# Cross-attention with residual, then a gated feed-forward with zero-point and scale weights

A Trainium2 kernel in raw Bass, and a series of changes to it. Each change is traced through the code, then its result is given.

The kernel normalises 128-row tiles of x, each holding two batches of 64 rows, and attends to ctx with eight heads per batch; the residual result is normalised again and fed to a gated feed-forward. A prologue takes the first four tiles through attention. After it, a loop over `PLACES` interleaves the feed-forward matmuls of one group of four tiles with the attention bursts of the next. TensorE writes eight PSUM banks, ScalarE and VectorE evacuate them, and GpSimd takes the reciprocal square roots, the softmax weighting and parts of the elementwise work. Ordering between engines is by explicit semaphores, mostly one count per tile or per step, and the PSUM banks are shared between phases under those counts.

## The inputs

The reference program's inputs, by name, type and shape:

~~~text
x: float32 [32, 64, 512]
ctx_4096: float32 [32, 64, 512]
L0_xattn_Wq: float32 [64, 64]
L0_xattn_bq: float32 [64]
L0_xattn_Wk: float32 [64, 64]
L0_xattn_bk: float32 [64]
L0_xattn_Wv: float32 [64, 64]
L0_xattn_bv: float32 [64]
L0_xattn_Wo: float32 [64, 64]
L0_xattn_bo: float32 [64]
L0_ffn_gate_w: int32 [512, 1792]
L0_ffn_gate_z: int32 [4, 1792]
L0_ffn_gate_s: float32 [4, 1792]
L0_ffn_up_w: int32 [512, 1792]
L0_ffn_up_z: int32 [4, 1792]
L0_ffn_up_s: float32 [4, 1792]
L0_ffn_down_w: int32 [1792, 512]
L0_ffn_down_z: int32 [14, 512]
L0_ffn_down_s: float32 [14, 512]
~~~

## The kernel

This version passes the check below. Parts that the changes do not touch are left out, as marked.

~~~python
from contextlib import ExitStack
import concourse.bass as bass
from concourse import mybir
F32 = mybir.dt.float32
F32R = mybir.dt.float32r
I32 = mybir.dt.int32
ALU = mybir.AluOpType
ACT = mybir.ActivationFunctionType
AX_X = mybir.AxisListType.X
P = 128
EPS = 1e-5
def xattn_ffn(nc, x, ctx, Wq, bq, Wk, bk, Wv, bv, Wo, bo,
              gate_w, gate_z, gate_s, up_w, up_z, up_s, down_w, down_z, down_s, out):
    B, D, L = x.shape
    Lh = 64
    NC = L // P
    NT = B * D // P
    I = gate_w.shape[1]
    NG = L // P
    NI = I // P
    CT = 4
    NCH = NT // CT
    CR = CT * P
    NS = NCH * NI
    SCALE = 1.0 / Lh ** 0.5
    assert 2 * D == P and L == 512 and CT == NC == NG and NI % 2 == 0 and down_w.shape == (I, L)
    PRE = CT
    def step_at(q):
        n, r = (2 * (q // 8), q % 8) if q % 2 == 0 else (2 * ((q - 3) // 8) + 1, (q - 3) % 8)
        return (n, r // 2) if 0 <= n < NS else None
    def down_at(q):
        return divmod(q - LATE, NC) if 0 <= q - LATE < NC * NS else None
    LATE = 11
    PLACES = 4 * NS + LATE
    PER = 4 * NI
    burst_after = {1: ("SV", PRE)}
    norm1_at = [{} for _ in range(4)]
    norm2_at = [{} for _ in range(4)]
    x_after, y_add, swap_after, take_after = {}, {}, {}, {}
    for c in range(NCH - 1):
        q0, t0 = PER * c, CT * (c + 1)
        for (kind, j), q in zip((("QK", 1), ("M", 0), ("SV", 1), ("QK", 2), ("MA", 1), ("SV", 2), ("QK", 3), ("MA", 2),
                                 ("SV", 3), ("QK", 4), ("MA", 3), ("A", 3), ("SV", 4)),
                                (6, 9, 12, 16, 20, 23, 27, 31, 33, 38, 42, 46, 51) if c == 0 else
                                (1, 5, 7, 11, 17, 19, 25, 28, 30, 35, 38, 40, 43)):
            if t0 + j < NT:
                burst_after[q0 + q] = (kind, t0 + j)
        for j, at in enumerate(((0, 4, 4, 4), (8, 9, 9, 12), (17, 19, 20, 25), (29, 30, 35, 35)) if c == 0 else
                               ((-7, -3, -2, -2), (1, 4, 5, 5), (3, 5, 6, 16), (28, 30, 30, 31))):
            if t0 + 1 + j < NT:
                for table, q in zip(norm1_at, at):
                    table[PER * c + q] = t0 + 1 + j
        for j, at in enumerate(((21, 25, 26, 26), (33, 33, 39, 44), (43, 43, 44, 46), (47, 48, 48, 52)) if c == 0 else
                               ((19, 19, 22, 22), (29, 30, 31, 33), (39, 40, 42, 44), (43, 45, 46, 48))):
            for table, q in zip(norm2_at, at):
                table[PER * c + q] = t0 + j
        for j, q in enumerate((29, 46, 52, 53)):
            if c == 0 or j == CT - 1:
                x_after[PER * c + q] = t0 + j
        if c:
            for j, (q, q_take) in enumerate(((25, 31), (36, 42), (46, 52))):
                swap_after[PER * c + q] = ("X", t0 + j)
                take_after[PER * c + q_take] = t0 + j
    for c in range(1, NCH):
        for i, (q, q_add) in enumerate(((14, 19), (18, 24), (22, 29), (30, 38))):
            swap_after[PER * c + q] = ("Y", CT * (c - 1) + i)
            y_add[PER * c + q_add] = CT * (c - 1) + i
    swaps = [swap_after[q] for q in sorted(swap_after)]
    swap_no = {u: k for k, u in enumerate(swaps)}
    xs = [t for kind, t in swaps if kind == "X"]
    def home(kind, t):
        if kind == "X":
            return xs.index(t) % 2
        return (NT - 2, NT - 1)[t % 2] if t < CT else (2, 3)[t % 2]
    qk_after = {q: t for q, (kind, t) in burst_after.items() if kind == "QK"}
    sv_after = {q: t for q, (kind, t) in burst_after.items() if kind == "SV"}
    mix_after = {q: t for q, (kind, t) in burst_after.items() if kind in ("M", "MA")}
    res_after = {q: t - (kind == "MA") for q, (kind, t) in burst_after.items() if kind in ("A", "MA")}
    burst_seq = [burst_after[q] for q in sorted(burst_after)]
    before = {k: p for p, k in zip([("A", PRE - 1)] + burst_seq, burst_seq)}
    ring = [("X", t) for t in range(PRE)]
    for q in range(PLACES):
        if down_at(q):
            n, b = down_at(q)
            ring.append(("D", n, b))
            if n == NS - 1 and b >= 1:
                ring.append(("YB", b - 1))
        if q in x_after:
            ring.append(("X", x_after[q]))
    ring.append(("YB", NC - 1))
    slot = {u: i for i, u in enumerate(ring)}
    wide = slot["D", *down_at(PER * (NCH - 1))]
    wide += (2 - wide) % 4
    NB = NI // 2
    add_after = {0: 4, 1: 5, 4: 6, 7: 7, 12: 8, 21: 9, 28: 10, 31: 11, 37: 12, 38: 13}
    sub_after = {q: divmod(k, 2) for k, q in enumerate((2, 4, 15, 16, 19, 23, 31, 32, 35, 41, 42, 45, 49, 51))}
    with ExitStack() as keep:
        def sem(name):
            return keep.enter_context(nc.semaphore(name))
        def sb(name, shape, dt=F32, stack=keep):
            return stack.enter_context(nc.sbuf_tensor(name, shape, dt))
        x_sb = sb("x_sb", [P, NT, L])
        xT = sb("xT", [P, 2, 2, NG, CR], F32R)
        wgu = sb("wgu", [P, 2, NG, I], F32R)
        with ExitStack() as s1:
# ... lines 106 to 114 left out
        hr = sb("hr", [P, 2, 2, CR], F32R)
        with ExitStack() as s4:
            sg = sb("sg", [P, 2, NG, NI], F32, s4)
            ab = sb("ab", [P, 2, NG, NI], F32, s4)
            sp_ = sb("sp_", [P, 2, NG, NI], F32, s4)
            fl = sb("fl", [P, 2, NI], F32, s4)
            big = sb("big", [P, 2, 2, NI], F32, s4)
        t_sb = sb("t_sb", [P, 2, CR])
        u_sb = sb("u_sb", [P, CR])
        ctx_sb = sb("ctx_sb", [P, 2, L])
        xn = sb("xn", [P, 2, L])
        xn2 = sb("xn2", [P, 2, L])
        wraw = xn2[0:D, 0, 0:4 * D].rearrange("o (m i) -> o m i", m=4)
        s_raw = xn2[:, 1, 0:2 * P].rearrange("r (a p) -> r a p", a=2)
        b_row = xn2[:, 1, 2 * P:2 * P + 4 * D].rearrange("a (m o) -> a m o", m=4)
        b_hi, b_two, pick_r = (xT[:, 1, 0, 0, i * P:(i + 1) * P] for i in range(3))
        pick, ones = (xn2[:, 0, i * P:(i + 1) * P] for i in (2, 3))
        qkT = sb("qkT", [P, 2, 2 * NC * D])
        v_sb = sb("v_sb", [P, 2, 2, 4 * Lh])
        e_sb = sb("e_sb", [P, 2, 2, NC, D])
        aT = sb("aT", [P, 2, 4 * D])
        ident = sb("ident", [P, P])
        wqk = sb("wqk", [P, 2, 2 * D])
        wT = sb("wT", [P, 2, D])
        warm = sb("warm", [P, 1])
        bqk = sb("bqk", [P, 2, D])
# ... lines 141 to 152 left out
        z_out = nc.dram_tensor("z_out", [2, NG * I], F32)
        swap_d = nc.dram_tensor("swap_d", [len(swaps), 4, 32, 4, P], F32)
        banks = keep.enter_context(nc.psum_tensor("banks", [P, 8, 512], F32))
        G_BANK, U_BANK, RING_BANK = (0, 2), (1, 3), 4
# ... lines 157 to 160 left out
        s_ctx = [sem(f"s_ctx{i}") for i in range(2)]
        s_wgu = [sem(f"s_wgu{k}") for k in range(2 * NB)]
        s_zgu = [sem(f"s_zgu{k}") for k in range(2 * NB)]
        s_wd = [sem(f"s_wd{i}") for i in range(NB)]
        s_zd = [sem(f"s_zd{i}") for i in range(2)]
        s_zraw, s_zneg, s_zout, s_dif = sem("s_zraw"), sem("s_zneg"), sem("s_zout"), sem("s_dif")
        s_tr, s_tr2, s_trs, s_wT, s_prep, s_scl, s_low, s_inv, s_brow, s_bqk = (
            sem(n) for n in ("s_tr", "s_tr2", "s_trs", "s_wT", "s_prep", "s_scl", "s_low", "s_inv", "s_brow", "s_bqk"))
        s_st = [sem(f"s_st{m}") for m in range(2)]
        s_ag = [sem(f"s_ag{m}") for m in range(2)]
        s_ve = [sem(f"s_ve{m}") for m in range(2)]
        s_rs = [sem(f"s_rs{m}") for m in range(2)]
        s_nm = [sem(f"s_nm{m}") for m in range(2)]
        s_xn, s_xnp, s_xn2, s_xn2p, s_pr = (sem(n) for n in ("s_xn", "s_xnp", "s_xn2", "s_xn2p", "s_pr"))
        s_bQK, s_bS, s_bV, s_bM, s_bA = (sem(n) for n in ("s_bQK", "s_bS", "s_bV", "s_bM", "s_bA"))
        s_qk, s_qka, s_two, s_mx, s_sub, s_exp, s_sum, s_ri, s_p = (
            sem(n) for n in ("s_qk", "s_qka", "s_two", "s_mx", "s_sub", "s_exp", "s_sum", "s_ri", "s_p"))
        s_v, s_aT, s_x1 = sem("s_v"), sem("s_aT"), sem("s_x1")
        s_full, s_free, s_xhi = sem("s_full"), sem("s_free"), sem("s_xhi")
        s_swap, s_swo, s_xsw, s_ysw, s_xlo, s_yadd = (
            sem(n) for n in ("s_swap", "s_swo", "s_xsw", "s_ysw", "s_xlo", "s_yadd"))
        s_st4 = [sem(f"s_st4_{t}") for t in range(CT)]
        s_G = [sem(f"s_G{i}") for i in range(2)]
        s_U = [sem(f"s_U{i}") for i in range(2)]
        s_Gs = [sem(f"s_Gs{i}") for i in range(2)]
        s_Us = [sem(f"s_Us{i}") for i in range(2)]
        s_tanh, s_gt, s_uf, s_h, s_hi, s_lo = (
            sem(n) for n in ("s_tanh", "s_gt", "s_uf", "s_h", "s_hi", "s_lo"))
        s_lastn, s_lastX, s_lasthi, s_lastlo = (sem(n) for n in ("s_lastn", "s_lastX", "s_lasthi", "s_lastlo"))
        s_out = sem("s_out")
        def tiles(a):
            return a.rearrange("b d l -> (b d) l").rearrange("(t p) l -> p t l", p=P)
        xf, cf, of = tiles(x), tiles(ctx), tiles(out)
        def normed(t):
            return t % 2 if t < 2 * CT else 0
        def ctx_of(t):
            return ctx_pre[:, t, :] if t < PRE else ctx_sb[:, t % 2, :]
        def wait_ctx(eng, t):
            if t < PRE:
                eng.wait_ge(s_ctxp[t], 16)
            else:
                eng.wait_ge(s_ctx[t % 2], 16 * ((t - PRE) // 2 + 1))
        def wait_qk(eng, t):
            eng.wait_ge(s_qk, t + 1 if t <= PRE else PRE + 1 + 2 * (t - PRE))
            eng.wait_ge(s_qka, min(t, PRE) + 1)
        def pair(kind, t):
            if kind == "QK":
                return 0 if t < PRE else 2 if t == PRE else 6
            if kind == "V":
                return 6 if t >= PRE else 4 if t < PRE - 1 else 2
            return 2 if t < PRE and kind == "S" else 6
        def landed(kind, t, to):
            return x_sb[:, home(kind, t), :].rearrange(to, l=4, j=32)
        def blocks(bank):
            return banks[:, bank, :].rearrange("p (c r) -> p c r", c=NC)
        def unit_bank(u):
            if slot[u] < PRE:
                return RING_BANK + (slot[u] == PRE - 2)
            return RING_BANK + slot[u] % (2 if slot[u] < wide else 4)
        def freed_for(u):
            s = slot[u]
            if s < PRE:
                return (0, 1, 0)[s]
            return s - 1 if s < wide else min(s - 1, wide) if s < wide + 4 else s - 3
        def gu_piece(k):
            i, m = divmod(k, 2)
            return wgu[:, m, :, 2 * i * P:(2 * i + 2) * P]
        def flat(a):
            return a[:, :, :, :].rearrange("p m g t -> p (m g t)")
        block = keep.enter_context(nc.Block())
        @block.sync
        def _(sync):
            def load_x(t):
                sync.dma_start(x_sb[:, t, :], xf[:, t, :]).then_inc(s_x[t], 16)
            def load_ctx(t):
                if t < PRE:
                    sync.dma_start(ctx_pre[:, t, :], cf[:, t, :]).then_inc(s_ctxp[t], 16)
                    return
                if t >= PRE + 2:
                    sync.wait_ge(s_bV, t - 1)
                sync.dma_start(ctx_sb[:, t % 2, :], cf[:, t, :]).then_inc(s_ctx[t % 2], 16)
            def load_zeros(k):
                i, m = divmod(k, 2)
                z = z_out[m].rearrange("(g n) -> g n", g=NG)[:, 2 * i * P:(2 * i + 2) * P]
                sync.dma_start(gu_piece(k).bitcast(F32), z.partition_broadcast(P)).then_inc(s_zgu[k], 16)
            def load_down(i):
                b = slice(2 * i, 2 * i + 2)
                sync.dma_start(wd_in[:, b, :], down_w[2 * i * P:(2 * i + 2) * P, :].rearrange(
                    "(g p) n -> p g n", p=P)).then_inc(s_wd[i], 16)
                if i >= 2:
                    sync.wait_ge(s_dif, 2 * (i - 1))
                sync.dma_start(z_d[:, i % 2, :, :], down_z[b, :].partition_broadcast(P)).then_inc(s_zd[i % 2], 16)
# ... lines 253 to 326 left out
            def store(t):
                sync.wait_ge(s_yadd, t + 1)
                sync.dma_start(of[:, t, :], x_sb[:, t, :]).then_inc(s_st4[t] if t < CT else s_out, 16)
            for c in range(1, NCH):
                y, t = CT * (c - 1), CT * (c + 1)
# ... lines 332 to 356 left out
            for b in range(NC):
                sync.wait_ge(s_free, slot["YB", b] + 1)
                cols = slice(b * P, (b + 1) * P)
                sync.dma_start(of[:, NT - CT:, cols], x_sb[:, NT - CT:, cols]).then_inc(s_out, 16)
            for t in range(CT):
                sync.wait_ge(s_st4[t], 16)
            sync.wait_ge(s_out, 16 * (NT - CT))
        @block.gpsimd
        def _(pool):
            pool.memset(ident[:, :], 0.0).then_inc(s_id, 1)
            pool.memset(xn2[:, 1, 2 * P:3 * P], 0.0).then_inc(s_row, 1)
            pool.memset(wqk[:, :, :], 0.0).then_inc(s_row, 1)
            pool.wait_ge(s_id, 1)
            pool.affine_select(out=ident[:, :], in_=ident[:, :], compare_op=ALU.not_equal, fill=1.0,
                               base=0, pattern=[[-1, P]], channel_multiplier=1).then_inc(s_id, 1)
            pool.memset(power[:, :], -0.5).then_inc(s_id, 1)
            pool.memset(xn2[:, 0, 2 * P:], 0.0).then_inc(s_id, 1)
            for m, v in enumerate((bv, bo)):
                pool.dma_start(b_row[0:1, 2 + m, :], v.rearrange("(a o) -> a o", a=1)).then_inc(s_bvo, 16)
            pool.wait_ge(s_id, 4)
            pool.memset(pick[0:2], 1.0).then_inc(s_id, 1)
            pool.memset(ones[0:1], 1.0).then_inc(s_id, 1)
            pool.wait_ge(s_id, 6)
            pool.tensor_copy(pick_r, pick).then_inc(s_two, 1)
            def rstd(m, t):
                pool.wait_ge(s_ve[m], t + 1)
                pool.tensor_tensor(rs[:, m, t:t + 1], mv[:, m, t, 1:2], power[:, :], ALU.pow).then_inc(s_rs[m], 1)
            def weigh(t):
                pool.wait_ge(s_ri, t + 1)
                e = e_sb[:, t % 2, :, :, :].rearrange("p h c e -> p (h c) e")
                pool.tensor_tensor(e, e, ri[:, :].unsqueeze(2).to_broadcast([P, 2 * NC, D]), ALU.mult).then_inc(s_p, 1)
            def norm1(t):
                pool.wait_ge(s_nm[0], t + 1)
                pool.wait_ge(s_bQK, t - 1)
                pool.tensor_scalar(xn[:, t % 2, :], x_sb[:, t, :], rs[:, 0, t:t + 1], mv[:, 0, t, 0:1],
                                   ALU.mult, ALU.add).then_inc(s_xnp, 1)
            def norm2(t):
                pool.wait_ge(s_nm[1], t + 1)
                if t < 2 * CT:
                    pool.wait_ge(s_full, slot["X", t - 2] + 1)
                elif t % CT == 0:
                    pool.wait_ge(s_full, slot["X", t - (2 if t == 2 * CT else 1)] + 1)
                else:
                    pool.wait_ge(s_swap, swap_no["X", t - 1] + 1)
                pool.tensor_scalar(xn2[:, normed(t), :], x_sb[:, t, :], rs[:, 1, t:t + 1], mv[:, 1, t, 0:1],
                                   ALU.mult, ALU.add).then_inc(s_xn2p, 1)
            def add_weights(k):
                i, m = divmod(k, 2)
                pool.wait_ge(s_zgu[k], 16)
                pool.dma_start(gu_piece(k), (gate_w, up_w)[m][:, 2 * i * P:(2 * i + 2) * P].rearrange(
                    "(g p) n -> p g n", p=P), accum_op=ALU.add).then_inc(s_wgu[k], 16)
            def product(n):
                h = t_sb[:, n % 2, :]
                pool.wait_ge(s_gt, n + 1)
                pool.wait_ge(s_uf, n + 1)
                pool.tensor_tensor(h, h, u_sb[:, :], ALU.mult).then_inc(s_h, 1)
            def high(n):
                pool.wait_ge(s_h, n + 1)
                if n >= 2:
                    pool.wait_ge(s_full, slot["D", n - 2, NC - 1] + 1)
                else:
                    pool.wait_ge(s_bV, PRE)
                pool.tensor_copy(hr[:, n % 2, 0, :], t_sb[:, n % 2, :]).then_inc(s_hi, 1)
            def low(n):
                pool.wait_ge(s_hi, n + 1)
                pool.tensor_tensor(hr[:, n % 2, 1, :], t_sb[:, n % 2, :], hr[:, n % 2, 0, :].bitcast(F32),
                                   ALU.subtract).then_inc(s_lo, 1)
# ... lines 424 to 453 left out
            def ratios():
                pool.wait_ge(s_inv, 1)
                pool.tensor_tensor(ratio[:, :, :, :], sp_[:, :, 0:NG - 1, :], ab[:, :, 1:NG, :], ALU.mult).then_inc(s_low, 1)
                pool.tensor_scalar(half_g[:, :], sp_[:, 0, NG - 1, :], 0.5, None, ALU.mult).then_inc(s_low, 1)
                pool.wait_ge(s_low, 2)
                pool.tensor_tensor(last_u[:, :], half_g[:, :], sp_[:, 1, NG - 1, :], ALU.mult).then_inc(s_prep, 1)
# ... lines 460 to 472 left out
            add_weights(2)
            weigh(3)
            rstd(1, 1)
            rstd(1, 2)
            ratios()
            rstd(1, 3)
            for q in range(PLACES):
                at = step_at(q)
                if q in norm1_at[1]:
                    rstd(0, norm1_at[1][q])
                if q in norm2_at[1]:
                    rstd(1, norm2_at[1][q])
                if q in norm2_at[3]:
                    norm2(norm2_at[3][q])
                if q in norm1_at[3]:
                    norm1(norm1_at[3][q])
                if q - 4 in sv_after:
                    weigh(sv_after[q - 4])
                if at and at[1] == NG - 1:
                    product(at[0])
                    if at[0] < NS - 1:
                        high(at[0])
                    low(at[0])
                if q in add_after:
                    add_weights(add_after[q])
        @block.scalar
        def _(act):
            def load(s, dst, src):
                act.dma_start(dst, src).then_inc(s, 16)
# ... lines 502 to 504 left out
            act.wait_ge(s_row, 1)
            for m, v in enumerate((bq, bk)):
                load(s_bias, b_row[0:2, m, :], v.partition_broadcast(2))
            load(s_wsm2, wraw[:, 2, :], Wv)
# ... lines 509 to 511 left out
            def normalise(dst, m, t):
                act.wait_ge(s_nm[m], t + 1)
                return act.activation(dst, x_sb[:, t, :], ACT.Identity, bias=mv[:, m, t, 0:1],
                                      scale=rs[:, m, t:t + 1])
            def norm1(t):
                if t >= 2:
                    act.wait_ge(s_bQK, t - 1)
                normalise(xn[:, t % 2, :], 0, t).then_inc(s_xn, 1)
            def norm2(t):
                if t < 2:
                    act.wait_ge(s_tr2, 1)
                    act.wait_ge(s_trs, 1)
                else:
                    act.wait_ge(s_full, slot["X", t - 2] + 1)
                normalise(xn2[:, t % 2, :], 1, t).then_inc(s_xn2, 1)
            def take_v(t):
                act.wait_ge(s_bV, t + 1)
                if t >= PRE:
                    act.wait_ge(s_bS, t + 1)
                if t >= 2:
                    act.wait_ge(s_bA, t - 1)
                at = pair("V", t)
                act.activation(v_sb[:, t % 2, :, :], banks[:, at:at + 2, 256:512], ACT.Identity,
                               bias=bvo[:, 0:1]).then_inc(s_v, 1)
            def power_of(t):
                act.wait_ge(s_sub, t + 1)
                act.activation(e_sb[:, t % 2, :, :, :], e_sb[:, t % 2, :, :, :], ACT.Exp, scale=SCALE).then_inc(s_exp, 1)
            def take_a(t):
                act.wait_ge(s_bM, t + 1)
                if t >= 1:
                    act.wait_ge(s_bA, t)
                if t >= PRE:
                    act.wait_ge(s_x1, t)
                act.copy(aT[:, :, :], banks[:, 6:8, 0:256]).then_inc(s_aT, 1)
            def take_x(t):
                act.wait_ge(s_full, slot["X", t] + 1)
                c = t // CT
                if c >= 2:
                    act.wait_ge(s_U[1], 2 * NI * (c - 1))
                cols = slice(t % CT * P, (t % CT + 1) * P)
                act.copy(xT[:, c % 2, 0, :, cols], blocks(unit_bank(("X", t)))).then_inc(s_xhi, 1)
            def take_swapped(t):
                act.wait_ge(s_xsw, 64 * (xs.index(t) + 1))
# ... lines 555 to 560 left out
            def rescale(n, g):
                it = n % NI
                for bank, full, done, m in ((G_BANK[n % 2], s_G, s_Gs, 0), (U_BANK[n % 2], s_U, s_Us, 1)):
                    act.wait_ge(full[n % 2], NG * (n // 2) + g + 1)
                    act.activation(banks[:, bank, :], banks[:, bank, :], ACT.Copy,
                                   scale=ratio[:, m, g, it:it + 1]).then_inc(done[n % 2], 1)
            def gate(n):
                it = n % NI
                act.wait_ge(s_G[n % 2], NG * (n // 2 + 1))
                if n >= 2:
                    act.wait_ge(s_lo, n - 1)
                act.activation(t_sb[:, n % 2, :], banks[:, G_BANK[n % 2], :], ACT.Tanh,
                               scale=half_g[:, it:it + 1]).then_inc(s_tanh, 1)
            def take_u(n):
                it = n % NI
                act.wait_ge(s_U[n % 2], NG * (n // 2 + 1))
                if n >= 1:
                    act.wait_ge(s_h, n)
                act.activation(u_sb[:, :], banks[:, U_BANK[n % 2], :], ACT.Copy,
                               scale=last_u[:, it:it + 1]).then_inc(s_uf, 1)
            def high(n):
                act.wait_ge(s_h, n + 1)
                act.wait_ge(s_full, slot["D", n - 2, NC - 1] + 1)
                act.copy(hr[:, n % 2, 0, :], t_sb[:, n % 2, :]).then_inc(s_hi, 1)
            def take_qk(t):
                act.wait_ge(s_bQK, t + 1)
                if t >= 1:
                    act.wait_ge(s_bS, t)
                act.copy(qkT[:, :, NC * D:].rearrange("p b (c o) -> p c b o", c=NC),
                         banks[:, pair("QK", t) + 1, :].rearrange("p (c b o) -> p c b o", c=NC, b=2)).then_inc(s_qka, 1)
            norm1(0)
            take_qk(0)
            act.wait_ge(s_zraw, 32)
            act.activation(z_neg, z_raw.bitcast(I32), ACT.Copy, scale=-1.0).then_inc(s_zneg, 1)
            norm1(1)
            act.wait_ge(s_trs, 1)
            ng = 2 * NG * NI
            act.copy(flat(sg), banks[:, 4, 0:ng]).then_inc(s_scl, 1)
            act.copy(sd[:, :, :].rearrange("p g c -> p (g c)"), banks[:, 4, ng:ng + NI * NC]).then_inc(s_scl, 1)
            norm1(2)
            power_of(0)
            take_qk(1)
            act.wait_ge(s_wT, 3)
            take_v(0)
            norm1(3)
            power_of(1)
            take_qk(2)
            take_a(0)
            take_v(1)
            power_of(2)
            take_qk(3)
            take_a(1)
            norm2(0)
            take_v(2)
            power_of(3)
            take_a(2)
            take_v(3)
            norm1(4)
# ... lines 619 to 631 left out
            for h, done in enumerate((s_lasthi, s_xhi)):
                act.wait_ge((s_lastX, s_full)[h], (1, PRE)[h])
                g = slice(2 * h, 2 * h + 2)
                act.copy(xT[:, 0, 0, g, t * P:(t + 1) * P], blocks(RING_BANK + h)[:, g, :]).then_inc(done, 1)
            take_qk(PRE)
            act.wait_ge(s_prep, 1)
            for q in range(PLACES):
                at = step_at(q)
                if at and at[1] < NG - 1:
                    rescale(*at)
                elif at:
                    gate(at[0])
                    take_u(at[0])
                    if at[0] == NS - 1:
                        high(at[0])
                if q in sv_after:
                    take_v(sv_after[q])
                if q - 3 in sv_after:
                    power_of(sv_after[q - 3])
                if q - 1 in mix_after:
                    take_a(mix_after[q - 1])
                if q in x_after:
                    take_x(x_after[q])
                if q in take_after:
                    take_swapped(take_after[q])
        @block.tensor
        def _(pe):
            HALVES = [slice(i * D, (i + 1) * D) for i in range(2)]
            TURNS = [(0, 0), (0, 1), (1, 0), (1, 1)]
            def project(t):
                at = pair("QK", t)
                wait_ctx(pe, t)
                pe.wait_ge(s_xnp, t - PRE)
                for m, src in enumerate((xn[:, t % 2, :], ctx_of(t))):
                    for c in range(NC):
                        for b, hp in TURNS:
                            r, k = HALVES[b], HALVES[hp]
                            h = 2 * c + hp
                            mm = pe.matmul(banks[k, at + b, (m * NC + c) * D:(m * NC + c + 1) * D],
                                           src[r, h * Lh:(h + 1) * Lh], wqk[r, m, b * D:(b + 1) * D], start=True, stop=True,
                                           skip_group_check=True)
                mm.then_inc(s_bQK, 1)
            def project_wide(t):
                at = pair("QK", t)
                pe.wait_ge(s_two, 4)
                two = b_two[:, D:2 * D].unsqueeze(1).to_broadcast([P, 2 * NC, D])
                pe.matmul(banks[:, at + 1, :].rearrange("p (n o) -> p n o", o=D), pick_r, two,
                          start=True, stop=False, skip_group_check=True)
                wait_ctx(pe, t)
                pe.wait_ge(s_xn, t + 1)
                for m, src in enumerate((xn[:, t % 2, :], ctx_of(t))):
                    for c in range(NC):
                        mm = pe.matmul(blocks(at + m)[:, c, :], src[:, c * P:(c + 1) * P], wqk[:, m, :],
                                       start=m == 0, stop=True, skip_group_check=True)
                mm.then_inc(s_bQK, 1)
            def score(t):
                at = pair("S", t)
                wait_qk(pe, t)
                for c in range(NC):
                    for hp, b in TURNS:
                        r, o = HALVES[hp], HALVES[b]
                        mm = pe.matmul(banks[o, at + hp, c * D:(c + 1) * D], qkT[r, b, c * D:(c + 1) * D],
                                       qkT[r, b, (NC + c) * D:(NC + c + 1) * D], start=True, stop=True)
                mm.then_inc(s_bS, 1)
            def values(t):
                wait_ctx(pe, t)
                for b, g in TURNS:
                    r, o = HALVES[b], HALVES[g]
                    mm = pe.matmul(banks[o, pair("V", t) + b, 256:512], wT[r, 0, :], ctx_of(t)[r, g * 256:(g + 1) * 256],
                                   start=True, stop=True)
                mm.then_inc(s_bV, 1)
            def mix(t):
                pe.wait_ge(s_p, t + 1)
                for j in range(NC):
                    for b, g in TURNS:
                        r, o = HALVES[b], HALVES[g]
                        h = NC * g + j
                        mm = pe.matmul(banks[o, 6 + b, j * D:(j + 1) * D], e_sb[r, t % 2, h % 2, h // 2, :], wT[r, 1, :],
                                       start=True, stop=True)
                mm.then_inc(s_bM, 1)
            def apply(t):
                at = pair("A", t)
                pe.wait_ge(s_aT, t + 1)
                pe.wait_ge(s_v, t + 1)
                for j in range(NC):
                    for g, b in TURNS:
                        r, o = HALVES[g], HALVES[b]
                        mm = pe.matmul(banks[o, at + g, 256 + j * Lh:256 + (j + 1) * Lh],
                                       aT[r, b, j * D:(j + 1) * D], v_sb[r, t % 2, b, j * Lh:(j + 1) * Lh],
                                       start=True, stop=True)
                mm.then_inc(s_bA, 1)
            def free_slot(u):
                if freed_for(u) > 0:
                    pe.wait_ge(s_free, freed_for(u))
                if slot[u] == wide:
                    pe.wait_ge(s_x1, NT)
                return banks[:, unit_bank(u), :]
            def turn_x(t):
                bank = free_slot(("X", t))
                if t < PRE:
                    pe.wait_ge(s_xn2, t + 1)
                else:
                    pe.wait_ge(s_xn2p, t - PRE + 1)
                for g in range(NG):
                    mm = pe.transpose(bank[:, g * P:(g + 1) * P], xn2[:, normed(t), g * P:(g + 1) * P], ident[:, :])
                mm.then_inc(s_full, 1)
            def turn_last(b):
                bank = free_slot(("YB", b))
                pe.wait_ge(s_free, slot["D", NS - 1, b] + 1)
                for i in range(CT):
                    mm = pe.transpose(bank[:, i * P:(i + 1) * P], yT[(NCH - 1) % 2][:, b, i * P:(i + 1) * P],
                                      ident[:, :])
                mm.then_inc(s_full, 1)
            def gate_up(n, g):
                c, it = divmod(n, NI)
# ... lines 747 to 761 left out
                for bank, full, done, last, m in ((G_BANK[n % 2], s_G, s_Gs, s_gt, 0),
# ... lines 763 to 770 left out
                    pe.matmul(banks[:, bank, :], w, xT[:, c % 2, 1, g, :], start=False, stop=True,
                              skip_group_check=True).then_inc(full[n % 2], 1)
            def down(n, b):
                it = n % NI
# ... lines 775 to 780 left out
                pe.matmul(bank, w, hr[:, n % 2, 0, :], start=True, stop=False)
                pe.matmul(bank, w, hr[:, n % 2, 1, :], start=False, stop=True).then_inc(s_full, 1)
            def wait_burst(kind, t):
                if kind == "QK":
                    wait_qk(pe, t)
                elif kind == "SV":
                    pe.wait_ge(s_sub, t + 1)
                    pe.wait_ge(s_v, t + 1)
                elif kind == "A":
                    pe.wait_ge(s_x1, t + 1)
                else:
                    pe.wait_ge(s_aT, t + 1)
            def stir(n, bank=RING_BANK + 1):
                while n > 0:
                    k = min(n, NC)
                    pe.matmul(blocks(bank)[:, 0:k, :], ident[:, :], ident[:, :].unsqueeze(1).to_broadcast([P, k, P]),
                              start=True, stop=True)
                    n -= k
# ... lines 799 to 801 left out
            for m in range(2):
                for r in HALVES:
                    mm = pe.matmul(banks[r, 4, m * D:(m + 1) * D], wraw[:, m, :], ident[0:D, 0:D], start=True, stop=True)
            mm.then_inc(s_tr, 1)
            pe.wait_ge(s_id, 6)
            pe.wait_ge(s_bias, 32)
            pe.matmul(banks[:, 7, 0:2 * D], ones, b_row[:, 0:2, :], start=True, stop=True).then_inc(s_brow, 1)
            stir(3)
            pe.wait_ge(s_wT, 1)
            project_wide(0)
            pe.wait_ge(s_bqk, 1)
# ... lines 813 to 817 left out
            for m in range(2):
                for r in HALVES:
                    mm = pe.matmul(banks[r, 7, 4 * D + m:4 * D + m + 1], b_row[0:1, 2 + m, :], ones[0:1, 0:1],
                                   start=True, stop=True)
            mm.then_inc(s_tr2, 1)
            pe.wait_ge(s_sc, 48)
            ng, nd = 2 * NG * NI, NI * NC
# ... lines 825 to 827 left out
            project_wide(1)
            pe.wait_ge(s_wT, 3)
            pe.wait_ge(s_scl, 2)
            values(0)
            pe.wait_ge(s_sub, 1)
            score(1)
            project_wide(2)
            pe.wait_ge(s_sub, 2)
            stir(1, 2)
            mix(0)
            score(2)
            apply(0)
            values(1)
            project_wide(3)
            pe.wait_ge(s_x1, 1)
            mix(1)
            pe.wait_ge(s_sub, 3)
            stir(2, 2)
            score(3)
            apply(1)
            values(2)
            stir(2, 0)
            pe.wait_ge(s_x1, 2)
            mix(2)
            pe.wait_ge(s_sub, PRE)
# ... lines 853 to 856 left out
            stir(2, 0)
            pe.wait_ge(s_x1, 3)
            mix(3)
            stir(3, 0)
# ... lines 861 to 864 left out
            for h, (n, done) in enumerate(((s_lastn, s_lastX), (s_xn2, s_full))):
                pe.wait_ge(s_free, (PRE - 2, PRE - 1)[h])
                pe.wait_ge(n, (1, PRE)[h])
                for g in range(2 * h, 2 * h + 2):
                    mm = pe.transpose(banks[:, RING_BANK + h, g * P:(g + 1) * P],
                                      xn2[:, (PRE - 1) % 2, g * P:(g + 1) * P], ident[:, :])
                mm.then_inc(done, 1)
            stir(2, U_BANK[0])
            for q in range(PLACES):
# ... lines 874 to 898 left out
        def _(dve):
            def stats(m, t):
                if m == 0:
                    dve.wait_ge(s_x[t], 16)
                else:
                    dve.wait_ge(s_x1, t + 1)
                dve.bn_stats(st6[:, m, :], x_sb[:, t, :]).then_inc(s_st[m], 1)
                dve.wait_ge(s_st[m], t + 1)
# ... lines 907 to 909 left out
            def shift(m, t):
                dve.wait_ge(s_rs[m], t + 1)
                dve.tensor_scalar(mv[:, m, t, 0:1], mv[:, m, t, 0:1], rs[:, m, t:t + 1], -1.0,
                                  ALU.mult, ALU.mult).then_inc(s_nm[m], 1)
            def take_qk(t, b):
                at = pair("QK", t)
                dve.wait_ge(s_bQK, t + 1)
                if t >= 1:
                    dve.wait_ge(s_bS, t)
                if t <= PRE:
                    q = qkT[:, :, 0:NC * D].rearrange("p b (c o) -> p c b o", c=NC)
                    s = banks[:, at, :].rearrange("p (c b o) -> p c b o", c=NC, b=2)
                    bias = bqk[:, 0, :].unsqueeze(1).unsqueeze(1).to_broadcast([P, NC, 2, D])
                    dve.tensor_tensor(q, s, bias, ALU.add).then_inc(s_qk, 1)
                    return
                q = qkT[:, b, :].rearrange("p (m c o) -> p m c o", m=2, c=NC)
                s = banks[:, at + b, :].rearrange("p (m c o) -> p m c o", m=2, c=NC)
                dve.tensor_tensor(q, s, bqk[:, :, :].unsqueeze(2).to_broadcast([P, 2, NC, D]), ALU.add).then_inc(s_qk, 1)
            def scores(t):
                at = pair("S", t)
                return banks[:, at:at + 2, 0:256].rearrange("p h (c e) -> p h c e", e=D)
            def heads(a):
                return a[:, :].rearrange("p (h c) -> p h c", h=2)
            def most(t):
                dve.wait_ge(s_bS, t + 1)
                if t >= PRE:
                    dve.wait_ge(s_v, t + 1)
                dve.tensor_reduce(heads(mx), scores(t), AX_X, ALU.max).then_inc(s_mx, 1)
            def less_max(t):
                dve.wait_ge(s_mx, t + 1)
                if t >= 2:
                    dve.wait_ge(s_bM, t - 1)
                dve.tensor_tensor(e_sb[:, t % 2, :, :, :], scores(t), heads(mx).unsqueeze(3).to_broadcast([P, 2, NC, D]),
                                  ALU.subtract).then_inc(s_sub, 1)
# ... lines 944 to 951 left out
            def residual(t):
                at = pair("A", t)
                dve.wait_ge(s_bA, t + 1)
                if t >= PRE and t % CT < CT - 1:
                    dve.wait_ge(s_bM, t + 2)
                x = x_sb[:, t, :].rearrange("p (g l) -> p g l", g=2)
                dve.scalar_tensor_tensor(x, banks[:, at:at + 2, 256:512], bvo[:, 1:2], x,
                                         ALU.add, ALU.add).then_inc(s_x1, 1)
            def rest_x(t):
                dve.wait_ge(s_xhi, t + 1)
                c = t // CT
                cols = slice(t % CT * P, (t % CT + 1) * P)
                dve.tensor_tensor(xT[:, c % 2, 1, :, cols], blocks(unit_bank(("X", t))),
                                  xT[:, c % 2, 0, :, cols].bitcast(F32), ALU.subtract).then_inc(s_free, 1)
# ... lines 966 to 980 left out
            def rest_swapped(t):
                dve.wait_ge(s_xhi, t + 1)
                c = t // CT
                cols = slice(t % CT * P, (t % CT + 1) * P)
                hi, lo = (xT[:, c % 2, i, :, cols].rearrange("p g (l j) -> p g l j", l=4) for i in range(2))
                dve.tensor_tensor(lo, landed("X", t, "p (l g j) -> p g l j"), hi.bitcast(F32),
                                  ALU.subtract).then_inc(s_xlo, 1)
            def less_zeros(i, half):
                dve.wait_ge(s_wd[i], 16)
                dve.wait_ge(s_zd[i % 2], 16 * (i // 2 + 1))
                b = 2 * i + half
                dve.tensor_tensor(wd[:, b, :], wd_in[:, b, :], z_d[:, i % 2, half, :], ALU.subtract).then_inc(s_dif, 1)
            def inverse():
                dve.wait_ge(s_pr, 10)
                dve.reciprocal(ab[:, :, 1:NG, :], sp_[:, :, 1:NG, :]).then_inc(s_inv, 1)
            def gated(n):
                t = t_sb[:, n % 2, :]
                dve.wait_ge(s_tanh, n + 1)
                dve.scalar_tensor_tensor(t, t, 1.0, banks[:, G_BANK[n % 2], :], ALU.add, ALU.mult).then_inc(s_gt, 1)
            def take_down(n, b):
                c, it = divmod(n, NI)
# ... lines 1002 to 1012 left out
            def add_y(t):
                dve.wait_ge(s_ysw, 64 * (t + 1))
                x = x_sb[:, t, :].rearrange("p (b l i) -> p b l i", b=4, l=4)
                dve.tensor_tensor(x, landed("Y", t, "p (l b j) -> p b l j"), x, ALU.add).then_inc(s_yadd, 1)
            def add_last(b):
                dve.wait_ge(s_full, slot["YB", b] + 1)
                y = x_sb[:, NT - CT:, b * P:(b + 1) * P]
                dve.tensor_tensor(y, blocks(unit_bank(("YB", b))), y, ALU.add).then_inc(s_free, 1)
            dve.memset(warm[:, 0:1], 0.0).then_inc(s_warm, 1)
            def take_w(i):
                dve.wait_ge((s_tr, s_tr2)[i], 1)
                w = banks[:, 4 + 3 * i, 2 * i * D:(2 * i + 2) * D].rearrange("p (m o) -> p m o", m=2)
                if i == 0:
# ... lines 1026 to 1029 left out
                else:
                    copy = dve.tensor_copy(wT[:, :, :], w)
                copy.then_inc(s_wT, 1)
            stats(0, 0)
            take_w(0)
# ... lines 1035 to 1044 left out
            take_w(1)
            dve.tensor_copy(bvo[:, :], banks[:, 7, 4 * D:4 * D + 2]).then_inc(s_wT, 1)
            most(0)
            less_max(0)
# ... lines 1049 to 1055 left out
            most(2)
            dve.wait_ge(s_wT, 3)
            residual(0)
            less_max(2)
# ... lines 1060 to 1128 left out
_INS = ["x", "ctx_4096", "L0_xattn_Wq", "L0_xattn_bq", "L0_xattn_Wk", "L0_xattn_bk", "L0_xattn_Wv", "L0_xattn_bv",
        "L0_xattn_Wo", "L0_xattn_bo", "L0_ffn_gate_w", "L0_ffn_gate_z", "L0_ffn_gate_s", "L0_ffn_up_w",
        "L0_ffn_up_z", "L0_ffn_up_s", "L0_ffn_down_w", "L0_ffn_down_z", "L0_ffn_down_s"]
def kernel(**inputs):
# ... lines 1133 to 1137 left out
    for name in _INS:
        a = np.ascontiguousarray(inputs[name])
        arrays[f"in_{name}"] = a
        args.append(nc.dram_tensor(f"in_{name}", a.shape, mybir.dt.from_np(a.dtype), kind="ExternalInput").ap())
    out = nc.dram_tensor("out", arrays["in_x"].shape, F32, kind="ExternalOutput").ap()
# ... lines 1143 to 1145 left out
~~~

## The check

Each version is built for the chip and then run in the instruction-level simulator with its race detector on. The run must end, and the outputs must be finite and agree with the reference within bounds. A version can fail by a data race (a PSUM bank conflict among them), a semaphore race, a deadlock, NaN or inf, wrong values, a read of memory that it has not written, or a refusal by the build. The simulator fills memory that was never written with NaN and refuses most reads of bytes that still belong to an earlier tile.

## Change 1, to the kernel above

~~~diff
--- before.py
+++ after.py
@@ -121,6 +121,7 @@
             big = sb("big", [P, 2, 2, NI], F32, s4)
         t_sb = sb("t_sb", [P, 2, CR])
         u_sb = sb("u_sb", [P, CR])
+        wo_two = u_sb[:, 0:2 * D]
         ctx_sb = sb("ctx_sb", [P, 2, L])
         xn = sb("xn", [P, 2, L])
         xn2 = sb("xn2", [P, 2, L])
@@ -175,7 +176,7 @@
         s_bQK, s_bS, s_bV, s_bM, s_bA = (sem(n) for n in ("s_bQK", "s_bS", "s_bV", "s_bM", "s_bA"))
         s_qk, s_qka, s_two, s_mx, s_sub, s_exp, s_sum, s_ri, s_p = (
             sem(n) for n in ("s_qk", "s_qka", "s_two", "s_mx", "s_sub", "s_exp", "s_sum", "s_ri", "s_p"))
-        s_v, s_aT, s_x1 = sem("s_v"), sem("s_aT"), sem("s_x1")
+        s_v, s_aT, s_x1, s_wo = sem("s_v"), sem("s_aT"), sem("s_x1"), sem("s_wo")
         s_full, s_free, s_xhi = sem("s_full"), sem("s_free"), sem("s_xhi")
         s_swap, s_swo, s_xsw, s_ysw, s_xlo, s_yadd = (
             sem(n) for n in ("s_swap", "s_swo", "s_xsw", "s_ysw", "s_xlo", "s_yadd"))
@@ -366,6 +367,7 @@
             pool.memset(ident[:, :], 0.0).then_inc(s_id, 1)
             pool.memset(xn2[:, 1, 2 * P:3 * P], 0.0).then_inc(s_row, 1)
             pool.memset(wqk[:, :, :], 0.0).then_inc(s_row, 1)
+            pool.memset(wo_two, 0.0).then_inc(s_wo, 1)
             pool.wait_ge(s_id, 1)
             pool.affine_select(out=ident[:, :], in_=ident[:, :], compare_op=ALU.not_equal, fill=1.0,
                                base=0, pattern=[[-1, P]], channel_multiplier=1).then_inc(s_id, 1)
@@ -598,6 +600,11 @@
             act.copy(flat(sg), banks[:, 4, 0:ng]).then_inc(s_scl, 1)
             act.copy(sd[:, :, :].rearrange("p g c -> p (g c)"), banks[:, 4, ng:ng + NI * NC]).then_inc(s_scl, 1)
             norm1(2)
+            act.wait_ge(s_wo, 1)
+            act.wait_ge(s_wT, 2)
+            for b in range(2):
+                h = slice(b * D, (b + 1) * D)
+                act.copy(wo_two[h, h], wT[h, 1, :]).then_inc(s_wo, 1)
             power_of(0)
             take_qk(1)
             act.wait_ge(s_wT, 3)
@@ -703,6 +710,10 @@
             def mix(t):
                 pe.wait_ge(s_p, t + 1)
                 for j in range(NC):
+                    if t < PRE:
+                        mm = pe.matmul(banks[:, 6 + j // 2, j % 2 * P:(j % 2 + 1) * P],
+                                       e_sb[:, t % 2, j % 2, j // 2 * 2:j // 2 * 2 + 2, :].rearrange("p g e -> p (g e)"), wo_two, start=True, stop=True)
+                        continue
                     for b, g in TURNS:
                         r, o = HALVES[b], HALVES[g]
                         h = NC * g + j
@@ -716,8 +727,10 @@
                 for j in range(NC):
                     for g, b in TURNS:
                         r, o = HALVES[g], HALVES[b]
+                        a = aT[r, j // 2, (j % 2 * 2 + b) * D:(j % 2 * 2 + b + 1) * D] if t < PRE else \
+                            aT[r, b, j * D:(j + 1) * D]
                         mm = pe.matmul(banks[o, at + g, 256 + j * Lh:256 + (j + 1) * Lh],
-                                       aT[r, b, j * D:(j + 1) * D], v_sb[r, t % 2, b, j * Lh:(j + 1) * Lh],
+                                       a, v_sb[r, t % 2, b, j * Lh:(j + 1) * Lh],
                                        start=True, stop=True)
                 mm.then_inc(s_bA, 1)
             def free_slot(u):
@@ -834,6 +847,7 @@
             project_wide(2)
             pe.wait_ge(s_sub, 2)
             stir(1, 2)
+            pe.wait_ge(s_wo, 3)
             mix(0)
             score(2)
             apply(0)
~~~

For t < PRE the change has mix multiply two adjacent e_sb blocks by a block-diagonal Wo in wo_two, copied from wT into u_sb, and re-indexes aT in apply. Two things are to be checked: whether the block pair read by each mix matmul holds heads j and NC + j as score lays them out, and whether s_wT and s_wo order wo_two's fill before mix(0).

`score` writes head 2c + hp at bank `at + hp`, columns `c * D:(c + 1) * D`, so `e_sb[:, t % 2, hp, c, :]` holds head 2c + hp. For t < PRE, `mix` reads parity j % 2 and blocks `j // 2 * 2:j // 2 * 2 + 2`. With j = 0 these are c = 0 and 1, heads 0 and 2; j = 1 gives heads 1 and 3, j = 2 heads 4 and 6, j = 3 heads 5 and 7. `apply` multiplies the two partition halves by `v_sb` of heads j and 4 + j. Weights of heads 2, 3, 4 and 5 therefore meet the values of heads 4, 5, 2 and 3: half of the eight heads are wrong in each of the first four tiles.

The fill is ordered. The memset brings `s_wo` to 1, ScalarE waits for that and for `s_wT` at 2, which `take_w(1)` supplies, and its two copies bring `s_wo` to 3. `pe.wait_ge(s_wo, 3)` stands in front of `mix(0)`. The reads of `wo_two` are synchronised, and the attention sums are still wrong.

Verdict: it gives wrong values.

Result: the version gave wrong values.

~~~text
output 0 (32, 64, 512): relative error 9.088e-02 (under 2e-2 is asked for); farthest at (6, 28, 382): 0.8597143888473511 for -0.8135430812835693
~~~

## Change 2, to the kernel above

~~~diff
--- before.py
+++ after.py
@@ -121,6 +121,7 @@
             big = sb("big", [P, 2, 2, NI], F32, s4)
         t_sb = sb("t_sb", [P, 2, CR])
         u_sb = sb("u_sb", [P, CR])
+        wo_two = u_sb[:, 0:2 * D]
         ctx_sb = sb("ctx_sb", [P, 2, L])
         xn = sb("xn", [P, 2, L])
         xn2 = sb("xn2", [P, 2, L])
@@ -175,7 +176,7 @@
         s_bQK, s_bS, s_bV, s_bM, s_bA = (sem(n) for n in ("s_bQK", "s_bS", "s_bV", "s_bM", "s_bA"))
         s_qk, s_qka, s_two, s_mx, s_sub, s_exp, s_sum, s_ri, s_p = (
             sem(n) for n in ("s_qk", "s_qka", "s_two", "s_mx", "s_sub", "s_exp", "s_sum", "s_ri", "s_p"))
-        s_v, s_aT, s_x1 = sem("s_v"), sem("s_aT"), sem("s_x1")
+        s_v, s_aT, s_x1, s_wo = sem("s_v"), sem("s_aT"), sem("s_x1"), sem("s_wo")
         s_full, s_free, s_xhi = sem("s_full"), sem("s_free"), sem("s_xhi")
         s_swap, s_swo, s_xsw, s_ysw, s_xlo, s_yadd = (
             sem(n) for n in ("s_swap", "s_swo", "s_xsw", "s_ysw", "s_xlo", "s_yadd"))
@@ -366,6 +367,7 @@
             pool.memset(ident[:, :], 0.0).then_inc(s_id, 1)
             pool.memset(xn2[:, 1, 2 * P:3 * P], 0.0).then_inc(s_row, 1)
             pool.memset(wqk[:, :, :], 0.0).then_inc(s_row, 1)
+            pool.memset(wo_two, 0.0).then_inc(s_wo, 1)
             pool.wait_ge(s_id, 1)
             pool.affine_select(out=ident[:, :], in_=ident[:, :], compare_op=ALU.not_equal, fill=1.0,
                                base=0, pattern=[[-1, P]], channel_multiplier=1).then_inc(s_id, 1)
@@ -598,6 +600,11 @@
             act.copy(flat(sg), banks[:, 4, 0:ng]).then_inc(s_scl, 1)
             act.copy(sd[:, :, :].rearrange("p g c -> p (g c)"), banks[:, 4, ng:ng + NI * NC]).then_inc(s_scl, 1)
             norm1(2)
+            act.wait_ge(s_wo, 1)
+            act.wait_ge(s_wT, 2)
+            for b in range(2):
+                h = slice(b * D, (b + 1) * D)
+                act.copy(wo_two[h, h], wT[h, 1, :]).then_inc(s_wo, 1)
             power_of(0)
             take_qk(1)
             act.wait_ge(s_wT, 3)
@@ -688,9 +695,10 @@
                 at = pair("S", t)
                 wait_qk(pe, t)
                 for c in range(NC):
+                    at_c = (c % 2 * 2 + c // 2 if t < PRE else c) * D
                     for hp, b in TURNS:
                         r, o = HALVES[hp], HALVES[b]
-                        mm = pe.matmul(banks[o, at + hp, c * D:(c + 1) * D], qkT[r, b, c * D:(c + 1) * D],
+                        mm = pe.matmul(banks[o, at + hp, at_c:at_c + D], qkT[r, b, c * D:(c + 1) * D],
                                        qkT[r, b, (NC + c) * D:(NC + c + 1) * D], start=True, stop=True)
                 mm.then_inc(s_bS, 1)
             def values(t):
@@ -716,8 +724,10 @@
                 for j in range(NC):
                     for g, b in TURNS:
                         r, o = HALVES[g], HALVES[b]
+                        a = aT[r, j // 2, (j % 2 * 2 + b) * D:(j % 2 * 2 + b + 1) * D] if t < PRE else \
+                            aT[r, b, j * D:(j + 1) * D]
                         mm = pe.matmul(banks[o, at + g, 256 + j * Lh:256 + (j + 1) * Lh],
-                                       aT[r, b, j * D:(j + 1) * D], v_sb[r, t % 2, b, j * Lh:(j + 1) * Lh],
+                                       a, v_sb[r, t % 2, b, j * Lh:(j + 1) * Lh],
                                        start=True, stop=True)
                 mm.then_inc(s_bA, 1)
             def free_slot(u):
@@ -834,6 +844,7 @@
             project_wide(2)
             pe.wait_ge(s_sub, 2)
             stir(1, 2)
+            pe.wait_ge(s_wo, 3)
             mix(0)
             score(2)
             apply(0)
~~~

The change fills a block-diagonal wo_two in u_sb, permutes score's columns for t < PRE, re-indexes aT in apply for those tiles, and leaves mix's matmuls as they are. Two things are to be checked: whether mix's index h // 2 into e_sb selects the head that score stored there, and whether apply's aT slices match the layout that mix and take_a produce.

For t < PRE, `at_c` sends c = 0, 1, 2, 3 to blocks 0, 2, 1, 3. Block 1 of `e_sb` then holds c = 2, heads 4 and 5, and block 2 holds c = 1, heads 2 and 3. `mix` still takes h = NC * g + j from `e_sb[r, t % 2, h % 2, h // 2, :]`, so h = 2 and 3 select heads 4 and 5, and h = 4 and 5 select heads 2 and 3. Four of eight heads are exchanged.

`mix` writes batch b to bank `6 + b`, block j, and `take_a` copies banks 6 and 7 straight into `aT`, so `aT[r, b, j * D:(j + 1) * D]` is batch b. `apply` reads index j // 2 and block j % 2 * 2 + b instead. At j = 0, b = 1 it takes batch 0's block 1 for batch 1, a second fault. The two do not cancel: at g = 0, j = 1, b = 0 `apply` reads block 2, which `mix` filled as h = 2 from head 4, and multiplies it by head 1's values. Only 2 of the 16 (g, j, b) products are right, and the first four tiles come out wrong.

Verdict: it gives wrong values.

Result: the version gave wrong values.

~~~text
output 0 (32, 64, 512): relative error 1.181e-01 (under 2e-2 is asked for); farthest at (2, 18, 243): 4.085230350494385 for 2.0370397567749023
~~~

## Change 3, to the kernel above

This one passes the check and is taken as given; later changes start from it.

~~~diff
--- before.py
+++ after.py
@@ -175,7 +175,7 @@
         s_bQK, s_bS, s_bV, s_bM, s_bA = (sem(n) for n in ("s_bQK", "s_bS", "s_bV", "s_bM", "s_bA"))
         s_qk, s_qka, s_two, s_mx, s_sub, s_exp, s_sum, s_ri, s_p = (
             sem(n) for n in ("s_qk", "s_qka", "s_two", "s_mx", "s_sub", "s_exp", "s_sum", "s_ri", "s_p"))
-        s_v, s_aT, s_x1 = sem("s_v"), sem("s_aT"), sem("s_x1")
+        s_v, s_aT, s_x1, s_wo = sem("s_v"), sem("s_aT"), sem("s_x1"), sem("s_wo")
         s_full, s_free, s_xhi = sem("s_full"), sem("s_free"), sem("s_xhi")
         s_swap, s_swo, s_xsw, s_ysw, s_xlo, s_yadd = (
             sem(n) for n in ("s_swap", "s_swo", "s_xsw", "s_ysw", "s_xlo", "s_yadd"))
~~~

## Change 4, on top of change 3

~~~diff
--- before.py
+++ after.py
@@ -121,6 +121,7 @@
             big = sb("big", [P, 2, 2, NI], F32, s4)
         t_sb = sb("t_sb", [P, 2, CR])
         u_sb = sb("u_sb", [P, CR])
+        wo_two = u_sb[:, 0:2 * D]
         ctx_sb = sb("ctx_sb", [P, 2, L])
         xn = sb("xn", [P, 2, L])
         xn2 = sb("xn2", [P, 2, L])
@@ -366,6 +367,7 @@
             pool.memset(ident[:, :], 0.0).then_inc(s_id, 1)
             pool.memset(xn2[:, 1, 2 * P:3 * P], 0.0).then_inc(s_row, 1)
             pool.memset(wqk[:, :, :], 0.0).then_inc(s_row, 1)
+            pool.memset(wo_two, 0.0).then_inc(s_wo, 1)
             pool.wait_ge(s_id, 1)
             pool.affine_select(out=ident[:, :], in_=ident[:, :], compare_op=ALU.not_equal, fill=1.0,
                                base=0, pattern=[[-1, P]], channel_multiplier=1).then_inc(s_id, 1)
@@ -598,6 +600,11 @@
             act.copy(flat(sg), banks[:, 4, 0:ng]).then_inc(s_scl, 1)
             act.copy(sd[:, :, :].rearrange("p g c -> p (g c)"), banks[:, 4, ng:ng + NI * NC]).then_inc(s_scl, 1)
             norm1(2)
+            act.wait_ge(s_wo, 1)
+            act.wait_ge(s_wT, 2)
+            for b in range(2):
+                h = slice(b * D, (b + 1) * D)
+                act.copy(wo_two[h, h], wT[h, 1, :]).then_inc(s_wo, 1)
             power_of(0)
             take_qk(1)
             act.wait_ge(s_wT, 3)
@@ -688,9 +695,10 @@
                 at = pair("S", t)
                 wait_qk(pe, t)
                 for c in range(NC):
+                    at_c = (c % 2 * 2 + c // 2 if t < PRE else c) * D
                     for hp, b in TURNS:
                         r, o = HALVES[hp], HALVES[b]
-                        mm = pe.matmul(banks[o, at + hp, c * D:(c + 1) * D], qkT[r, b, c * D:(c + 1) * D],
+                        mm = pe.matmul(banks[o, at + hp, at_c:at_c + D], qkT[r, b, c * D:(c + 1) * D],
                                        qkT[r, b, (NC + c) * D:(NC + c + 1) * D], start=True, stop=True)
                 mm.then_inc(s_bS, 1)
             def values(t):
@@ -703,6 +711,10 @@
             def mix(t):
                 pe.wait_ge(s_p, t + 1)
                 for j in range(NC):
+                    if t < PRE:
+                        mm = pe.matmul(banks[:, 6 + j // 2, j % 2 * P:(j % 2 + 1) * P],
+                                       e_sb[:, t % 2, j % 2, j // 2 * 2:j // 2 * 2 + 2, :].rearrange("p g e -> p (g e)"), wo_two, start=True, stop=True)
+                        continue
                     for b, g in TURNS:
                         r, o = HALVES[b], HALVES[g]
                         h = NC * g + j
@@ -716,8 +728,10 @@
                 for j in range(NC):
                     for g, b in TURNS:
                         r, o = HALVES[g], HALVES[b]
+                        a = aT[r, j // 2, (j % 2 * 2 + b) * D:(j % 2 * 2 + b + 1) * D] if t < PRE else \
+                            aT[r, b, j * D:(j + 1) * D]
                         mm = pe.matmul(banks[o, at + g, 256 + j * Lh:256 + (j + 1) * Lh],
-                                       aT[r, b, j * D:(j + 1) * D], v_sb[r, t % 2, b, j * Lh:(j + 1) * Lh],
+                                       a, v_sb[r, t % 2, b, j * Lh:(j + 1) * Lh],
                                        start=True, stop=True)
                 mm.then_inc(s_bA, 1)
             def free_slot(u):
~~~

For t < PRE the change permutes score's columns, has mix multiply head pairs by a block-diagonal wo_two held in u_sb, and re-indexes apply, with no s_wo wait on TensorE. Two things are to be checked: whether mix(0)'s wait on s_p also orders ScalarE's writes of wo_two before its reads, and whether score, mix and apply agree on each head's place.

`mix(0)` waits for `s_p`, which `weigh` raises behind `s_ri`. TensorE meets another wait first: `score(1)` precedes `mix(0)`, and its `wait_qk` asks `s_qka` for min(1, 4) + 1 = 2. The second increment is `take_qk(1)`'s, issued on ScalarE after both `wo_two` copies. ScalarE's queue is strict FIFO and attached increments fire on completion (the Trainium skill, "PSUM — Partial Sum Buffer"), so both copies precede `mix(0)`. The copies follow the memset by `act.wait_ge(s_wo, 1)` and `wT` by `s_wT` at 2. That wait closes no circle: `power_of(0)` already needs `less_max(0)`, which VectorE issues after `take_w(1)`. `take_u` overwrites `u_sb` only after ScalarE's `s_lastX` wait, raised by a transpose behind `mix(3)`. `u_sb` is allocated after `s4` closes, but `t_sb` comes before it: if freed space is handed out again in order, the 4096 bytes per partition of `t_sb` cover the 120 * NI bytes of the five `s4` tensors (1680 at NI = 14, since `add_after` ends with piece 13), and `wo_two` touches none of them.

`at_c` puts c = 0, 2, 1, 3 in blocks 0 to 3. `mix` at j reads parity j % 2 and blocks 0-1 or 2-3, which are heads j and 4 + j. Block-diagonal `wo_two` leaves batch b in bank 6 + j // 2, block j % 2 * 2 + b, exactly `apply`'s slice of `aT`.

Verdict: it passes the check.

Result: the version passed the check.
